# A change to a kernel

A Trainium2 kernel in Tile. Each change is traced through the code before it is run; then its result is given, and at the end why.

## The kernel

This version passes the check below. Parts that the changes do not touch are left out, as marked.

~~~python
from collections import deque
from contextlib import ExitStack
import concourse.bass as bass
import concourse.tile as tile
from concourse import mybir
from concourse.masks import make_identity, make_upper_triangular
from concourse._compat import with_exitstack
F32 = mybir.dt.float32
BF16 = mybir.dt.bfloat16
I32 = mybir.dt.int32
AF = mybir.ActivationFunctionType
ALU = mybir.AluOpType
AX = mybir.AxisListType
PSUM = bass.MemoryType.PSUM
P = 128
TS = 16
SC = 4
NS = 2
# ... lines 19 to 35 left out
):
    nc = tc.nc
    B, T, D = x.shape
    G3 = w_ih.shape[1]
    E = w_gate.shape[1]
    IM = w_down.shape[1]
    ISH = w_sh_down.shape[0]
    NQ = D // P
    NB = T // TS
    NSH = ISH // IM
    NF = IM // P
    assert B * TS == P and D == 512 and G3 == 3 * D and IM == 256 and ISH % IM == 0
    NTOK = B * T
    NT = (2 * NTOK - E) // P + E
    NM = NTOK // P
    NW = NQ + NF
    assert NT <= P and E * NW == 2 * 2 * 3 * NQ
    const = ctx.enter_context(tc.tile_pool(name="const", bufs=1))
    wts = ctx.enter_context(tc.tile_pool(name="wts", bufs=1))
    xpool = ctx.enter_context(tc.tile_pool(name="xpool", bufs=3))
    state = ctx.enter_context(tc.tile_pool(name="state", bufs=1))
    two = ctx.enter_context(tc.tile_pool(name="two", bufs=2))
    three = ctx.enter_context(tc.tile_pool(name="three", bufs=3))
    dram = ctx.enter_context(tc.tile_pool(name="dram", bufs=1, space=bass.MemoryType.DRAM))
    ps_gru = ctx.enter_context(tc.tile_pool(name="ps_gru", bufs=1, space=PSUM))
    ps_mm = ctx.enter_context(tc.tile_pool(name="ps_mm", bufs=3, space=PSUM))
    ps_o = ctx.enter_context(tc.tile_pool(name="ps_o", bufs=2, space=PSUM))
    ctx.enter_context(tc.manual_schedule())
    x_tiles = {}
    NG = 4
    turns = [(j, c, slice(32 * j + TS * c, 32 * j + TS * (c + 1))) for j in range(4) for c in range(2)]
    def load_x(k):
        xt = xpool.tile([P, NG, P], F32, tag="x", name=f"x_{k}")
        v = x.rearrange("(g c) t (j m) -> j c t g m", c=2, j=4)
        for j, c, ps in turns:
            nc.sync.dma_start(xt[ps], v[j, c, k * TS : (k + 1) * TS])
        x_tiles[k] = xt
    def load_x_plain(k):
        xt = xpool.tile([P, D], F32, tag="x", name=f"x_{k}")
        nc.sync.dma_start(xt, x[:, k * TS : (k + 1) * TS, :])
        x_tiles[k] = xt
    def by_state(w):
        v = w.rearrange("(j q i) n -> j i q n", j=4, i=32)
        return [(slice(32 * j, 32 * j + 32), v[j]) for j in range(4)]
    we = wts.tile([P, E, NW, D], F32, name="we")
    wih = we[:, E - 2 : E].rearrange("p e w n -> p (e w n)").rearrange("p (q n) -> p q n", q=NQ)
    whh = we[:, E - 4 : E - 2].rearrange("p e w n -> p (e w n)").rearrange("p (q n) -> p q n", q=NQ)
    bias = const.tile([P, G3], F32, name="bias")
    bias_h = we[:, 0, 0:2].rearrange("p w n -> p (w n)")
    load_x_plain(0)
    for q in range(NQ):
        if q == NQ - 1:
            nc.sync.dma_start(bias, b_ih.partition_broadcast(P))
            nc.sync.dma_start(bias_h, b_hh[0 : 2 * D].partition_broadcast(P))
# ... lines 90 to 92 left out
    for g in (0, 2, 1):
        cols = slice(g * D, (g + 1) * D)
        nc.sync.dma_start(whh[:, :, cols], w_hh_v[:, :, cols])
    load_x(2)
    h = state.tile([P, NQ, 32], F32, name="h")
    nc.vector.memset(h, 0.0)
    h0v = h0.rearrange("b (q j i) -> b j q i", q=NQ, j=4)
    for j in range(4):
        nc.scalar.dma_start(h[32 * j : 32 * j + B], h0v[:, j])
    nc.scalar.activation(const.tile([P, 1], F32, name="warm"), h[:, 0, B : B + 1], AF.Sigmoid)
    wg = wts.tile([P, NQ, 32], F32, name="wg")
    nc.vector.memset(wg, 0.0)
    wsu = [wts.tile([P, NQ, 2, IM], F32, name=f"wsu_{c}") for c in range(NSH)]
    wsd = [wts.tile([P, NF, D], F32, name=f"wsd_{c}") for c in range(NSH)]
    loads = deque()
    def load(*parts):
        def issue():
            for tile_, src in parts:
                nc.gpsimd.dma_start(tile_, src)
        loads.append(issue)
    def load_shared():
        load((wg[:, :, 0:E], w_gate.rearrange("(q p) e -> p q e", p=P)))
        up = w_sh_gate_up.rearrange("d (two c f) -> two c d f", two=2, f=IM)
        down = w_sh_down.rearrange("(c f p) n -> c p f n", p=P, f=NF)
        for c in range(NSH):
            for two_i in range(2):
                src = up[two_i, c].rearrange("(q p) f -> p q f", p=P)
                for qs in (slice(0, NQ // 2), slice(NQ // 2, NQ)):
                    load((wsu[c][:, qs, two_i, :], src[:, qs]))
            for f in range(NF):
                load((wsd[c][:, f, :], down[c][:, f, :]))
    def load_expert(e):
        for ps, src in by_state(w_gate_up[e]):
            load((we[ps, e, 0:NQ, :], src))
# ... lines 127 to 134 stand in the diff
    make_identity(nc, ident)
    banks = {g: ps_gru.tile([P, D], F32, name=f"ps_{g}") for g in "rnz"}
    for bank in banks.values():
        nc.tensor.matmul(
            bank[:, 0:P], seeds[0][:, 0, 0:P], seeds[0][:, 0, 0:P], start=True, stop=True
        )
    xT_of = {}
    def turn_x_plain(k):
        ps = ps_o.tile([P, NQ, P], F32, tag="po", name=f"xTp_{k}")
        xt = x_tiles.pop(k)
        for q in range(NQ):
            nc.tensor.transpose(ps[:, q, :], xt.rearrange("p (m q) -> p q m", q=NQ)[:, q], ident)
        xT_of[k] = two.tile([P, NG, NQ, 32], F32, tag="xrT", name=f"xT_{k}")
        nc.vector.tensor_copy(
# ... lines 149 to 155 stand in the diff
    ones = const.tile([P, P], BF16, name="ones")
    nc.gpsimd.memset(ones, 1.0)
    before = const.tile([P, E, E], F32, name="before")
    upto = const.tile([P, E, E], F32, name="upto")
    nc.gpsimd.memset(before, 0.0)
    nc.gpsimd.memset(upto, 0.0)
    for e in range(E):
        if e:
            nc.gpsimd.memset(before[:, e, 0:e], 1.0)
        nc.gpsimd.memset(upto[:, e, 0 : e + 1], 1.0)
    def counting(name, n, base, step, channel):
        i = const.tile([P, n], I32, name=f"{name}_i")
        nc.gpsimd.iota(i, [[step, n]], base=base, channel_multiplier=channel)
        f = const.tile([P, n], F32, name=name)
        nc.vector.tensor_copy(f, i)
        return f
    part = counting("part", 1, 0, 0, 1)
# ... lines 173 to 177 left out
    seq_i = const.tile([P, 1], I32, name="seq_i")
    nc.gpsimd.iota(seq_i, [[0, 1]], base=0, channel_multiplier=1)
    nc.vector.tensor_scalar(seq_i, seq_i, TS.bit_length() - 1, None, ALU.arith_shift_right)
    nc.vector.tensor_scalar(seq_i, seq_i, T - TS, None, ALU.mult)
    nc.vector.tensor_tensor(row_of, row_of, seq_i, ALU.add)
    said_0 = const.tile([P, E, 2], F32, name="said_0")
    said = [const.tile([P, 2, 2], F32, name=f"said_{i}") for i in range(1, 3)]
    sel = const.tile([P, E], F32, name="sel")
    nc.vector.tensor_reduce(
        sel, ident.rearrange("p (q x) -> p x q", q=4)[:, 0:E, :], AX.X, ALU.add
    )
    gi = const.tile([P, 4, 3, P], F32, name="gi")
    gi_dram = [
        [
            dram.tile([4, B, TS, P], F32, name=f"gid_n_{i}"),
            dram.tile([4, B, TS, 2 * P], F32, name=f"gid_rz_{i}"),
        ]
        for i in range(NB)
    ]
    b_hn = b_hh[2 * D : G3].rearrange("(q j i) -> j q i", q=NQ, j=4)
    for j in range(4):
        nc.gpsimd.dma_start(
# ... lines 200 to 205 stand in the diff
    lanes = we[:, 1, 1, 0:P].bitcast(I32)
    nc.gpsimd.iota(lanes, [[T, B], [1, TS]], base=0, channel_multiplier=0)
    nc.vector.memset(vacant[:, :, 1], 0.0)
    nc.vector.tensor_copy(vacant[:, :, 0], lanes)
    load((listed[0 : E * NM], vacant), (listed[E * NM : E * NM + 1], vacant[0:1]))
    spare = deque()
    def for_transposes(shape, name):
        spare.rotate(-1)
# ... lines 214 to 219 stand in the diff
            xT.rearrange("p g q s -> p (g q s)"), x_tiles.pop(k).rearrange("p g (i q) -> p g q i", q=NQ)
        )
        xT_of[k] = xT
        if k + 1 < NB:
            load_x(k + 1)
    def multiply(ps, lhs, rhs, start, stop):
        for c in range(4):
            nc.tensor.matmul(
                ps[32 * c : 32 * c + 32],
                lhs(c),
                rhs,
                start=start,
                stop=stop,
                skip_group_check=True,
# ... lines 234 to 255 stand in the diff
                lambda c: xT_of[k][:, c, q, :],
                wih[:, q, g * D + cols.start : g * D + cols.stop],
                start=(q == 0 and cols.start == 0),
                stop=(q == NQ - 1 and cols.stop == D),
            )
# ... lines 261 to 266 stand in the diff
                by_group(bias[:, g * D : (g + 1) * D]),
                ALU.add,
            )
            if g > 0:
                to = gi_dram[k][g % 2].rearrange("j b t n -> (b t) j n")
                projected.add((k, "rzn"[g]))
                by = nc.sync if k else nc.scalar
                if g == 1:
                    by.dma_start(to.rearrange("p j (a n) -> p j a n", a=2), gi[:, :, 0:2, :])
                else:
                    by.dma_start(to, gi[:, :, 2, :])
        return [
            matmul_piece(lambda cols, q=q: issue(q, cols), end if q == NQ - 1 else None)
# ... lines 280 to 306 stand in the diff
        return hc_of[k // 2][:, NG * (k % 2) : NG * (k % 2) + NG]
    def step(n):
        k, t = divmod(n, TS)
        c, ts = divmod(n, SC)
        hT, new = states[n % NH], states[(n + 1) % NH][:, :, 0:B]
        for g, bank in banks.items():
            a = "rzn".index(g)
            for q in range(NQ):
                for j in range(4):
                    nc.tensor.matmul(
                        bank[32 * j : 32 * j + B, 0:P].rearrange("b (k i) -> b k i", k=NQ),
                        hT[:, q, 0:B],
                        whh_v[:, q, a, j, :],
                        start=False,
                        stop=(q == NQ - 1),
                        skip_group_check=True,
                    )
# ... lines 324 to 354 stand in the diff
    lg_of, rank_of, any_of, places_of, chosen, weight_of = {}, {}, {}, {}, {}, {}
    count = const.tile([P, E], BF16, name="count")
    def choose(k):
        hc = hc_of_block(k)
        ps = ps_mm.tile([P, P + E], F32, tag="mm", name=f"lgp_{k}")
        for q in range(NQ):
            nc.tensor.matmul(
                ps[32 * q : 32 * q + 32, 0:P], wg[:, q, :], hc[:, :, q, :], start=True, stop=True
            )
        parts = two.tile([P, P], F32, tag="parts", name=f"parts_{k}", bufs=1)
        nc.scalar.copy(parts, ps[:, 0:P])
        lg_of[k] = ps, parts
    def sum_logits(k):
        ps, parts = lg_of[k]
        multiply(ps[:, P : P + E], columns(parts), sel, start=True, stop=True)
        lg = two.tile([P, E], F32, tag="lg", name=f"lg_{k}")
        nc.scalar.copy(lg, ps[:, P : P + E])
        lg_of[k] = lg
    def order_experts(k):
        lg = lg_of[k]
        of_j = lg.unsqueeze(1).broadcast_to([P, E, E])
        of_e = lg.unsqueeze(2).broadcast_to([P, E, E])
        gt = two.tile([P, E, E], F32, tag="gt", name=f"gt_{k}", bufs=1)
        eq = two.tile([P, E, E], F32, tag="eq", name=f"eq_{k}", bufs=1)
        nc.vector.tensor_tensor(gt, of_j, of_e, ALU.is_gt)
        nc.vector.tensor_tensor(eq, of_j, of_e, ALU.is_equal)
        nc.vector.tensor_tensor(eq, eq, before, ALU.mult)
        nc.vector.tensor_tensor(gt, gt, eq, ALU.add)
        rank = two.tile([P, E], F32, tag="rank", name=f"rank_{k}")
        nc.vector.tensor_reduce(rank, gt, AX.X, ALU.add)
        rank_of[k] = rank
    def weigh(k):
        lg, rank = lg_of.pop(k), rank_of.pop(k)
        ch = two.tile([P, 2, E], F32, tag="ch", name=f"ch_{k}")
        for i in range(2):
            nc.vector.tensor_scalar(ch[:, i, :], rank, float(i), None, ALU.is_equal)
        any_ = two.tile([P, E], BF16, tag="any", name=f"any_{k}")
        nc.vector.tensor_tensor(any_, ch[:, 0, :], ch[:, 1, :], ALU.add)
        any_of[k] = any_
        gap8 = two.tile([P, E], F32, tag="gap8", name=f"gap8_{k}")
        nc.vector.tensor_tensor(gap8, ch[:, 0, :], ch[:, 1, :], ALU.subtract)
        nc.vector.tensor_tensor(gap8, gap8, lg, ALU.mult)
        gap = two.tile([P, 1], F32, tag="gap", name=f"gap_{k}")
        nc.vector.tensor_reduce(gap, gap8, AX.X, ALU.add)
        w2 = two.tile([P, 2], F32, tag="w2", name=f"w2_{k}")
        nc.scalar.activation(w2[:, 0:1], gap, AF.Sigmoid)
        nc.scalar.activation(w2[:, 1:2], gap, AF.Sigmoid, scale=-1.0)
        chosen[k] = ch
        weight_of[k] = w2
    def weigh_all(k):
        ch, w2 = chosen.pop(k), weight_of.pop(k)
        comb = said_0[:, :, 1]
        nc.vector.tensor_scalar(comb, ch[:, 0, :], w2[:, 0:1], None, ALU.mult)
        nc.vector.scalar_tensor_tensor(comb, ch[:, 1, :], w2[:, 1:2], comb, ALU.mult, ALU.add)
# ... lines 409 to 420 stand in the diff
            last = two.tile([P, E], F32, tag="last", name="last", bufs=1)
            nc.vector.tensor_scalar(last, any_, ahead, behind, ALU.mult, ALU.add)
            pl = two.tile([P, E], I32, tag="pl_0", name="pl_0", bufs=1)
            nc.vector.tensor_tensor(pl, place, last, ALU.add)
            nc.vector.tensor_copy(count, any_)
        else:
            ch, w2 = chosen.pop(k), weight_of.pop(k)
            nc.vector.tensor_tensor(ch, ch, place.unsqueeze(1).broadcast_to([P, 2, E]), ALU.mult)
            plf = two.tile([P, 2], F32, tag="plf", name=f"plf_{k}")
            nc.vector.tensor_reduce(plf, ch, AX.X, ALU.add)
            pl = two.tile([P, 2], I32, tag="pl", name=f"pl_{k}")
            nc.vector.tensor_copy(pl, plf)
            nc.vector.tensor_scalar(
                said[k % 2][:, :, 0], row_of.broadcast_to([P, 2]), float(k * TS), None, ALU.add
            )
            nc.vector.tensor_copy(said[k % 2][:, :, 1], w2)
            nc.vector.tensor_tensor(count, count, any_, ALU.add)
        places_of[k] = pl
    def enter(k, i):
        pl = places_of[k]
        nc.gpsimd.indirect_dma_start(
            out=listed.rearrange("r p v -> (r p) v"),
            out_offset=bass.IndirectOffsetOnAxis(ap=pl[:, i : i + 1], axis=0),
            in_=(said[k % 2] if k else said_0)[:, i, :],
            in_offset=None,
        )
    def send_rows(k):
        hr = two.tile([P, NG, P], F32, tag="y", name=f"hr_{k}")
        nc.vector.transpose(
            hr.rearrange("p g m -> p (g m)"), hc_of_block(k).rearrange("p g q s -> p (g q s)")
        )
        v = rows.rearrange("(g c) t (j m) -> j c t g m", c=2, j=4)
        for j, c, ps in turns:
            nc.sync.dma_start(v[j, c, k * TS : (k + 1) * TS], hr[ps])
    laid = {}
    def small(shape, tag, dtype=F32):
        return two.tile([P, *shape], dtype, tag=tag, name=tag, bufs=1)
    def lay_tiles(part_no):
        if part_no == 0:
            ps = ps_mm.tile([P, E], F32, tag="mm", name="cntp")
            nc.tensor.matmul(ps, ones, count, start=True, stop=True)
            cnt = small([E], "cnt")
            nc.vector.tensor_copy(cnt, ps)
            more = small([E, NM], "parts")
            nc.vector.tensor_tensor(
                more,
                cnt.unsqueeze(2).broadcast_to([P, E, NM]),
                full.unsqueeze(1).broadcast_to([P, E, NM]),
                ALU.is_gt,
            )
            nt = small([E], "nte")
            nc.vector.tensor_reduce(nt, more, AX.X, ALU.add)
            ee = small([E, E], "ee")
            nc.vector.tensor_tensor(ee, upto, nt.unsqueeze(1).broadcast_to([P, E, E]), ALU.mult)
            cum = small([E], "cum")
            nc.vector.tensor_reduce(cum, ee, AX.X, ALU.add)
            past = small([E], "past")
            nc.vector.tensor_scalar(past, cum, part, None, ALU.is_le)
            ex = small([1], "ex")
            nc.vector.tensor_reduce(ex, past, AX.X, ALU.add)
            spread = small([NT + 1], "spread", BF16)
            nc.vector.tensor_scalar(spread[:, 0:NT], ident[:, 0:NT], ex, None, ALU.mult)
            nc.vector.tensor_tensor(spread[:, NT:], ident[:, 0:1], cum[:, E - 1 : E], ALU.mult)
            nc.vector.tensor_tensor(past, past, nt, ALU.mult)
            no = small([1], "no")
            nc.vector.tensor_reduce(no, past, AX.X, ALU.add)
            nc.vector.tensor_tensor(no, part, no, ALU.subtract)
            nc.vector.scalar_tensor_tensor(no, ex, float(NM), no, ALU.mult, ALU.add)
            at = small([1], "at", I32)
            nc.vector.tensor_scalar(at, no, float(E * NM), None, ALU.min)
            got = small([P, 2], "nT")
            nc.gpsimd.indirect_dma_start(
                out=got.rearrange("i p v -> i (p v)"),
                out_offset=None,
                in_=listed.rearrange("r p v -> r (p v)"),
                in_offset=bass.IndirectOffsetOnAxis(ap=at, axis=0),
            )
            laid.update(spread=spread, got=got)
        elif part_no == 1:
            ps = ps_mm.tile([P, NT + 1], F32, tag="mm", name="exp")
            nc.tensor.matmul(ps, ones, laid["spread"], start=True, stop=True)
            steer = small([NT + 1], "steer", I32)
            nc.vector.tensor_scalar(steer[:, 0:NT], ps[:, 0:NT], float(E - 1), None, ALU.min)
            nc.vector.tensor_copy(steer[:, NT:], ps[:, NT:])
            laid["steer"] = steer
        else:
            ps = for_transposes([2, P], "listp")
            for v in range(2):
                nc.tensor.transpose(ps[:, v, :], laid["got"][:, :, v], ident)
            row = small([NT], "row", I32)
            nc.vector.tensor_copy(row, ps[:, 0, 0:NT])
            share = small([NT], "share")
            nc.vector.tensor_copy(share, ps[:, 1, 0:NT])
            laid.update(row=row, share=share)
# ... lines 515 to 520 stand in the diff
        def up(q):
            if q == 0:
                box["ps"] = ps_mm.tile([P, 2 * IM], F32, tag="mm", name=f"gu_{name}")
            nc.tensor.matmul(box["ps"], lhs(q), w_up(q), start=(q == 0), stop=(q == NQ - 1))
            if q == NQ - 1:
                up_end()
        def up_end():
            box["act"] = three.tile([P, IM], F32, tag="act", name=f"act_{name}")
            gated(box["ps"], box["act"])
        def turn():
            ps = for_transposes([NF, P], f"actTp_{name}")
            for f in range(NF):
                nc.tensor.transpose(ps[:, f, :], box["act"][:, f * P : (f + 1) * P], ident)
            actT = two.tile([P, NF, P], F32, tag="again", name=f"actT_{name}")
            nc.scalar.copy(actT, ps)
            box["actT"] = actT
        def down(f):
            done(f, box["actT"][:, f, :], w_down_(f))
        return (
            [before_],
            [lambda q=q: up(q) for q in range(NQ)],
# ... lines 542 to 548 stand in the diff
    def shared_unit(m, u, n):
        c, f = divmod(u, NF)
        box = {}
        def up(two_i, qs):
            if two_i == 0 and qs[0] == 0:
                box["ps"] = ps_mm.tile([P, 2, 2 * P], F32, tag="mm", name=f"gu_s{u}_{m}")
            for q in qs:
                for g in range(4):
                    fs = slice(f * P + 32 * g, f * P + 32 * g + 32)
                    nc.tensor.matmul(
                        box["ps"][32 * g : 32 * g + 32, two_i, :],
                        wsu[c][:, q, two_i, fs],
                        hc_of[m][:, :, q, :],
                        start=(two_i == 0 and q == 0),
                        stop=(q == NQ - 1),
# ... lines 564 to 582 stand in the diff
                columns(box["act"][:, b * P : (b + 1) * P]),
                wsd[c][:, f, cols],
                start=(u == 0 and cols.start == 0),
# ... lines 586 to 594 stand in the diff
        )
    xr_of = {}
    def fetch_rows(i):
        if i < NT:
            xr_of[i] = xpool.tile([P, D], F32, tag="x", name=f"xr_{i}")
            nc.gpsimd.indirect_dma_start(
                out=xr_of[i],
                out_offset=None,
                in_=rows.rearrange("b t d -> (b t) d"),
                in_offset=bass.IndirectOffsetOnAxis(ap=laid["row"][:, i : i + 1], axis=0),
            )
    def tile_unit(i):
        box = {}
        def before_():
            ps = for_transposes([NQ, P], f"xrTp_{i}")
            xr = xr_of.pop(i)
            for q in range(NQ):
                nc.tensor.transpose(ps[:, q, :], xr[:, q * P : (q + 1) * P], ident)
            xrT = two.tile([P, NQ, P], F32, tag="xrT", name=f"xrT_{i}")
            nc.scalar.copy(xrT, ps)
            box["xrT"] = xrT
            if i + 2 not in (always, always + 1):
                fetch_rows(i + 2)
        def weights(w):
            if "e" not in box:
                box["e"] = nc.values_load(
                    laid["steer"][0:1, i : i + 1],
                    engines=(mybir.EngineType.PE,),
                    min_val=0,
                    max_val=E - 1,
                )
            return we[:, bass.ds(box["e"], 1), w, :].rearrange("p o n -> p (o n)")
        def done(f, lhs, rhs):
            if f == 0:
                box["y"] = ps_mm.tile([P, D], F32, tag="mm", name=f"yp_{i}")
            nc.tensor.matmul(box["y"], lhs, rhs, start=(f == 0), stop=(f == NF - 1))
            if f == NF - 1:
                y = two.tile([P, D], F32, tag="y", name=f"y_{i}")
                nc.vector.tensor_scalar(
                    y, box["y"], laid["share"][:, i : i + 1], None, ALU.mult
                )
                nc.gpsimd.indirect_dma_start(
                    out=out.rearrange("b t d -> (b t) d"),
                    out_offset=bass.IndirectOffsetOnAxis(
                        ap=laid["row"][:, i : i + 1], axis=0
                    ),
                    in_=y,
                    in_offset=None,
                    compute_op=ALU.add,
                )
        return unit(
            f"t{i}",
            box,
            lambda q: box["xrT"][:, q, :],
            lambda q: weights(q),
            lambda f: weights(NQ + f),
            done,
            before_,
        )
    queue = deque()
    under_way = {"up": None, "turn": None}
    down_later = deque()
    def feed_shared(m, u):
        up, down = shared_unit(m, u, NSH * NF)
        queue.extend(up)
        down_later.append(down)
        if len(down_later) > 2:
            queue.extend(down_later.popleft())
    def run_tile(stages):
        last, oldest = under_way["up"], under_way["turn"]
        ups = last[1] if last else []
        for work in [
            *(stages[0] if stages else []),
            *ups[: NQ // 2],
            *(oldest[2] if oldest else []),
            *ups[NQ // 2 :],
            *(oldest[3] if oldest else []),
        ]:
            work()
        under_way.update(up=stages, turn=last)
    nc.vector.transpose(states[0].rearrange("p q b -> p (q b)"), h.rearrange("p q i -> p (q i)"))
    nc.vector.tensor_tensor(bias[:, 0 : 2 * D], bias[:, 0 : 2 * D], bias_h, ALU.add)
# ... lines 677 to 683 stand in the diff
    projections = deque()
    for k in range(1, NB):
# ... lines 686 to 764 stand in the diff
        (22 * MM, lambda k: fetch_rows(0)), (22 * MM, lambda k: fetch_rows(1)),
    ]
    for u in range(NSH * NF):
        feed_shared(k // 2, u)
    while down_later:
        queue.extend(down_later.popleft())
    spent = 0.0
    while queue or routing:
# ... lines 773 to 781 stand in the diff
    tiles = nc.values_load(laid["steer"][0:1, NT : NT + 1], min_val=1, max_val=NT)
    def run_tiles(first, last):
        for i in range(first, last):
            run_tile(tile_unit(i))
        for _ in range(2):
            run_tile(None)
        assert not any(under_way.values())
    always = NTOK * 2 // P + 3
    run_tiles(0, always)
    with tc.If(tiles > always):
        fetch_rows(always)
        fetch_rows(always + 1)
        run_tiles(always, NT)
_INS = [
    "x", "cond_2048", "L0_cond_W_ih", "L0_cond_W_hh", "L0_cond_b_ih", "L0_cond_b_hh",
# ... lines 797 to 799 left out
def kernel(**inputs):
# ... lines 801 to 807 left out
    for name in _INS:
        a = _np.ascontiguousarray(inputs[name])
        arrays[f"in_{name}_dram"] = a
        args.append(nc.dram_tensor(f"in_{name}_dram", a.shape, _mybir.dt.from_np(a.dtype), kind="ExternalInput").ap())
    for i, (shape, dtype) in enumerate(_OUTS):
        dt = _mybir.dt.from_np(_np.dtype(dtype))
        args.append(nc.dram_tensor(f"out_{i}_dram", shape, dt, kind="ExternalOutput").ap())
# ... lines 815 to 818 left out
~~~

## The check

Each version is built for the chip and then run in the instruction-level simulator with its race detector on. The run must end, and the outputs must be finite and agree with the reference within bounds. A version can fail by a data race, a semaphore race, a deadlock, NaN or inf, wrong values, a read of memory that it has not written, or a refusal by the build. The simulator fills memory that was never written with NaN and refuses most reads of bytes that still belong to an earlier tile. Tile gives a tile its slot at its first write; tiles of one tag take their slots in the order in which the code first writes them, while other ready work may be reordered; a deadlock over slots is found when the kernel is built.

## Change 1, to the kernel above

~~~diff
--- before.py
+++ after.py
@@ -127,8 +127,8 @@
         for f in range(NF):
             load((we[:, e, NQ + f, :], w_down[e, f * P : (f + 1) * P, :]))
     seeds = [const.tile([P, SC, 2 * P], F32, name=f"seeds_{i}") for i in range(NS)]
-    seeds_n = const.tile([P, SC, P], F32, name="seeds_n")
-    seed_hn = const.tile([P, P], F32, name="seed_hn")
+    seeds_n = [const.tile([P, SC, P], F32, name=f"seeds_n_{i}") for i in range(NS)]
+    seed_hn = we[:, 0, 2, 0:P]
     states = [const.tile([P, NQ, 32], F32, name=f"hT_{i}") for i in range(NH)]
     nc.vector.memset(seeds[0], 0.0)
     ident = const.tile([P, P], F32, name="ident")
@@ -149,7 +149,7 @@
             xT_of[k].rearrange("p g q s -> p q g s"), ps.rearrange("p q (g s) -> p q g s", g=NG)
         )
     turn_x_plain(0)
-    for st in [seed_hn, *seeds[1:], seeds_n, *states]:
+    for st in [seed_hn, *seeds[1:], *states]:
         nc.vector.memset(st, 0.0)
     tri = const.tile([P, P], BF16, name="tri")
     make_upper_triangular(nc, tri, val=1.0, diag=False)
@@ -200,6 +200,8 @@
             seed_hn[32 * j : 32 * j + B].rearrange("b (q i) -> b q i", q=NQ),
             b_hn[j].partition_broadcast(B),
         )
+    for tile_ in seeds_n:
+        nc.gpsimd.tensor_copy(tile_, seed_hn.unsqueeze(1).broadcast_to([P, SC, P]))
     rows = dram.tile([B, T, D], F32, name="rows")
     listed = dram.tile([E * NM + 1, P, 2], F32, name="listed")
     vacant = we[:, 1, 0].rearrange("p (l v) -> p l v", v=2)[:, 0:P]
@@ -214,6 +216,7 @@
         n = shape[0] * (shape[1] if len(shape) > 1 else 1)
         bank = spare[0][:, 0:n]
         return bank if len(shape) == 1 else bank.rearrange("p (a b) -> p a b", b=shape[1])
+    turned_x = {}
     def transpose_x(k):
         xT = two.tile([P, NG, NQ, 32], F32, tag="xrT", name=f"xT_{k}")
         nc.vector.transpose(
@@ -234,22 +237,45 @@
             )
     def columns(t_):
         return lambda c: t_[:, 32 * c : 32 * c + 32]
-    MM, TR = 0.86, 0.12
-    HALVES = (slice(0, D // 2), slice(D // 2, D))
+    WINDOW = 1.1
+    afterwards = deque()
+    class Piece:
+        def __init__(self, issue, end=None, parts=NQ, cost=1, size=P):
+            self.issue, self.end, self.parts, self.cost, self.size = issue, end, parts, cost, size
+            self.done = 0
+        def left(self):
+            return (self.parts - self.done) * self.cost
+        def run(self, room):
+            a, b = self.done, self.parts
+            if room is not None:
+                b = min(b, a + int(room / self.cost + 0.5))
+            if b > a or self.parts == 0:
+                self.issue(slice(a * self.size, b * self.size))
+            self.done = b
+            if b == self.parts and self.end is not None:
+                self.end()
+            return (b - a) * self.cost
     def matmul_piece(issue, end=None):
-        def part(cols, last):
-            issue(cols)
-            if last and end is not None:
-                end()
-        return (
-            MM,
-            lambda: part(slice(0, D), True),
-            [(MM / 2, lambda i=i: part(HALVES[i], i == 1)) for i in range(2)],
-        )
+        return Piece(issue, end)
+    def afterward(cost, work):
+        item = [cost, work]
+        afterwards.append(item)
+        def needed():
+            while item in afterwards:
+                afterwards.popleft()[1]()
+        return needed
+    def catch_up(room):
+        while afterwards and (room is None or afterwards[0][0] <= room):
+            cost, work = afterwards.popleft()
+            work()
+            if room is not None:
+                room -= cost
     def project(k, g):
         box = {}
         def issue(q, cols):
             if q == 0 and cols.start == 0:
+                if k in turned_x:
+                    turned_x.pop(k)()
                 box["ps"] = ps_mm.tile([P, D], F32, tag="mm", name=f"gip_{k}_{g}")
             multiply(
                 box["ps"][:, cols],
@@ -261,6 +287,8 @@
         def by_group(t_):
             return t_.rearrange("p (q j i) -> p j q i", q=NQ, j=4)
         def end():
+            added[k, g] = afterward(0.66, add_bias)
+        def add_bias():
             nc.vector.tensor_tensor(
                 gi[:, :, g, :].rearrange("p j (q i) -> p j q i", q=NQ),
                 by_group(box["ps"]),
@@ -280,27 +308,28 @@
             for q in range(NQ)
         ]
     projected = set()
+    added = {}
     def load_seeds(c, of="nz"):
         k, o = divmod(c * SC, TS)
         steps = slice(o, o + SC)
         for g in of:
             assert (k, g) in projected
-            tile_, src = (seeds_n, gi_dram[k][0]) if g == "n" else (seeds[c % NS], gi_dram[k][1])
+            tile_, at_row, src = (
+                (seeds_n[c % NS], B, gi_dram[k][0]) if g == "n" else (seeds[c % NS], 0, gi_dram[k][1])
+            )
             for j in range(4):
                 by = nc.sync if c else nc.scalar
-                by.dma_start(tile_[32 * j : 32 * j + B], src[j, :, steps, :])
-    def turn_seeds(c):
-        nT_of[c] = two.tile([P, SC, NQ, 32], F32, tag="nT", name=f"nT_{c}", bufs=1)
-        nc.vector.transpose(
-            nT_of[c].rearrange("p t q b -> p (t q b)"), seeds_n.rearrange("p t a -> p (t a)")
-        )
-    nT_of = {}
+                row = 32 * j + at_row
+                by.dma_start(tile_[row : row + B], src[j, :, steps, :])
     def open_gate(n, g):
         if n >= T:
             return
         c, t = divmod(n, SC)
-        src = {"r": seeds[c % NS][:, t, 0:P], "z": seeds[c % NS][:, t, P : 2 * P], "n": seed_hn}
-        nc.scalar.copy(banks[g][:, 0:P], src[g])
+        if g == "n":
+            src = seeds_n[c % NS][:, t]
+        else:
+            src = seeds[c % NS][:, t].rearrange("p (a n) -> p a n", a=2)[:, "rz".index(g)]
+        nc.scalar.copy(banks[g][:, 0:P], src)
     whh_v = whh.rearrange("p q (a k j i) -> p q a j k i", a=3, k=NQ, j=4)
     hc_of = {}
     def hc_of_block(k):
@@ -324,31 +353,26 @@
         def turned(g):
             gT = state.tile([P, NQ, 32], F32, tag=f"{g}T", name=f"{g}T_{n}")
             nc.vector.transpose(gT.rearrange("p a b -> p (a b)"), banks[g][:, 0:P])
-            return gT[:, :, 0:B]
-        def made(name):
-            return state.tile([P, NQ, B], F32, tag=name, name=f"{name}_{n}")
-        gr = turned("r")
-        r = made("r")
-        nc.scalar.activation(r, gr, AF.Sigmoid)
+            return gT
+        r = turned("r")[:, :, 0:B]
+        nc.scalar.activation(r, r, AF.Sigmoid)
         open_gate(n + 1, "r")
-        gn = turned("n")
-        nt = made("nt")
-        nc.vector.tensor_tensor(nt, gn, r, ALU.mult)
+        nT = turned("n")
+        nc.vector.tensor_tensor(r, nT[:, :, 0:B], r, ALU.mult)
         open_gate(n + 1, "n")
-        nc.vector.tensor_tensor(nt, nT_of[c][:, ts, :, 0:B], nt, ALU.add)
-        nn = made("nn")
-        nc.scalar.activation(nn, nt, AF.Tanh)
-        gz = turned("z")
-        z = made("z")
-        nc.scalar.activation(z, gz, AF.Sigmoid)
+        nc.vector.tensor_tensor(r, nT[:, :, B : 2 * B], r, ALU.add)
+        nn = r
+        nc.scalar.activation(nn, nn, AF.Tanh)
+        z = turned("z")[:, :, 0:B]
+        nc.scalar.activation(z, z, AF.Sigmoid)
         open_gate(n + 1, "z")
-        hn = made("hn")
+        hn = state.tile([P, NQ, B], F32, tag="hn", name=f"hn_{n}")
         nc.vector.tensor_tensor(hn, hT[:, :, 0:B], nn, ALU.subtract)
         nc.vector.tensor_tensor(hn, z, hn, ALU.mult)
         nc.vector.tensor_tensor(new, nn, hn, ALU.add)
         if t == 0 and k % 2 == 0:
             hc_of[k // 2] = two.tile([P, 2 * NG, NQ, 32], F32, tag="hc", name=f"hc_{k // 2}")
-        nc.gpsimd.tensor_copy(
+        nc.scalar.copy(
             hc_of_block(k).rearrange("p g q (c t) -> p q g c t", t=TS)[:, :, :, :, t],
             new.rearrange("p q (g c) -> p q g c", c=2),
         )
@@ -409,12 +433,15 @@
         nc.vector.tensor_scalar(
             said_0[:, :, 0], row_of.broadcast_to([P, E]), 0.0, None, ALU.add
         )
-    def give_places(k):
-        any_ = any_of.pop(k)
+    def count_places(k):
+        any_ = any_of[k]
         ps = ps_mm.tile([P, E], F32, tag="mm", name=f"posp_{k}")
         multiply(ps, columns(tri), any_, start=True, stop=(k == 0))
         if k:
             multiply(ps, columns(ones), count, start=False, stop=True)
+        places_of[k] = ps
+    def give_places(k):
+        any_, ps = any_of.pop(k), places_of.pop(k)
         place = two.tile([P, E], F32, tag="place", name=f"place_{k}")
         nc.vector.tensor_tensor(place, ps, first_place, ALU.add)
         if k == 0:
@@ -515,6 +542,8 @@
     po_of = {}
     def gated(ps, act):
         nc.scalar.activation(act, ps[:, 0:IM], AF.Sigmoid)
+        weighted(ps, act)
+    def weighted(ps, act):
         nc.vector.tensor_tensor(act, ps[:, 0:IM], act, ALU.mult)
         nc.vector.tensor_tensor(act, ps[:, IM : 2 * IM], act, ALU.mult)
     def unit(name, box, lhs, w_up, w_down_, done, before_):
@@ -542,7 +571,7 @@
             [turn],
             [lambda f=f: down(f) for f in range(NF)],
         )
-    again = {}
+    again, summed = {}, {}
     def load_again(k):
         again[k] = two.tile([P, D], F32, tag="again", name=f"again_{k}")
         nc.sync.dma_start(again[k], x[:, k * TS : (k + 1) * TS, :])
@@ -564,19 +593,19 @@
                         skip_group_check=True,
                     )
             if two_i == 1 and qs[-1] == NQ - 1:
-                box["act"] = three.tile([P, 2 * P], F32, tag="act", name=f"act_s{u}_{m}")
-                gated(box["ps"].rearrange("p two t -> p (two t)"), box["act"])
+                act = three.tile([P, 2 * P], F32, tag="act", name=f"act_s{u}_{m}")
+                ps = box["ps"].rearrange("p two t -> p (two t)")
+                nc.scalar.activation(act, ps[:, 0:IM], AF.Sigmoid)
+                box["act"] = act
+                box["gated"] = afterward(0.9, lambda: weighted(ps, act))
         def up_piece(two_i):
-            half = NQ // 2
-            parts = (range(half), range(half, NQ))
-            return (
-                MM,
-                lambda: up(two_i, range(NQ)),
-                [(MM / 2, lambda qs=qs: up(two_i, qs)) for qs in parts],
-            )
+            return Piece(lambda qs: up(two_i, range(qs.start, qs.stop)), cost=2, size=1)
         def down(b, cols):
             k = 2 * m + b
+            box["gated"]()
             if u == 0 and cols.start == 0:
+                if k - 2 in summed:
+                    summed.pop(k - 2)()
                 po_of[k] = ps_o.tile([P, D], F32, tag="po", name=f"po_{k}")
             multiply(
                 po_of[k][:, cols],
@@ -586,9 +615,11 @@
                 stop=(u == n - 1 and cols.stop == D),
             )
             if u == n - 1 and cols.stop == D:
-                xt = again.pop(k)
-                nc.vector.tensor_tensor(xt, po_of.pop(k), xt, ALU.add)
-                nc.sync.dma_start(out[:, k * TS : (k + 1) * TS, :], xt)
+                summed[k] = afterward(0.66, lambda: add_up(k))
+        def add_up(k):
+            xt = again.pop(k)
+            nc.vector.tensor_tensor(xt, po_of.pop(k), xt, ALU.add)
+            nc.sync.dma_start(out[:, k * TS : (k + 1) * TS, :], xt)
         return (
             [up_piece(two_i) for two_i in range(2)],
             [matmul_piece(lambda cols, b=b: down(b, cols)) for b in range(2)],
@@ -677,7 +708,8 @@
     first = [project(0, g) for g in range(3)]
     for q in range(NQ):
         for g in range(3):
-            first[g][q][1]()
+            first[g][q].run(None)
+    catch_up(None)
     load_seeds(0, "z")
     load_seeds(0, "n")
     load_shared()
@@ -686,79 +718,83 @@
         for g in range(3):
             projections.extend(project(k, g))
             if g == 1 and k + 1 < NB:
-                projections.append((0, lambda k=k: transpose_x(k + 1)))
+                projections.append(
+                    Piece(lambda _: None, lambda k=k: turn_x_afterwards(k + 1), parts=0)
+                )
+    def turn_x_afterwards(k):
+        turned_x[k] = afterward(0.75, lambda: transpose_x(k))
     turn_x_plain(1)
     for _ in range(NQ + NQ // 2):
-        projections.popleft()[1]()
-    turn_seeds(0)
+        projections.popleft().run(None)
+    catch_up(None)
     load_seeds(1)
     for g in banks:
         open_gate(0, g)
     for k in range(NB):
         at = {}
-        def when(t, cost, work):
-            at.setdefault(t, []).append((cost, work))
+        def when(t, cost, busy, work):
+            at.setdefault(t, []).append((cost, busy, work))
         if k > 0:
             steps_ = (
-                (choose, 0.25), (sum_logits, 0.25), (order_experts, 0), (weigh, 0),
-                (give_places, 0.25), (send_rows, 0),
-            )
-            for t, (f, cost) in enumerate(steps_):
-                when(t, cost, lambda f=f, k=k: f(k - 1))
+                (choose, 1, 0), (sum_logits, 0.5, 0), (order_experts, 0, 1.2), (weigh, 0, 1.0),
+                (count_places, 0.5, 0), (give_places, 0, 1.2), (send_rows, 0, 0.75),
+            )
+            for t, (f, cost, busy) in enumerate(steps_):
+                when(t, cost, busy, lambda f=f, k=k: f(k - 1))
             if k == 1:
-                when(4, 0, lambda k=k: weigh_all(k - 1))
+                when(4, 0, 0.7, lambda k=k: weigh_all(k - 1))
             for i in range(2 if k > 1 else E):
-                when(5 + i if k > 1 else 5 + 4 * i // 3, 0, lambda k=k, i=i: enter(k - 1, i))
+                when(6 + i if k > 1 else 5 + 4 * i // 3, 0, 0, lambda k=k, i=i: enter(k - 1, i))
         if k > 1 and k % 2:
             for b in (3, 2):
-                when(6, 0, lambda k=k, b=b: load_again(k - b))
+                when(6, 0, 0, lambda k=k, b=b: load_again(k - b))
         if k == 2:
             for e in range(E - 4):
                 load_expert(e)
         if k == NB - 1:
             for e in (E - 2, E - 1):
                 load_expert(e)
-        quota = 33 * MM if k < 2 else sum(p[0] for p in projections) / max(1, NB - 1 - k)
+        quota = 33 * NQ if k < 2 else sum(p.left() for p in projections) / max(1, NB - 1 - k)
         while projections and quota > 0:
-            quota -= projections[0][0]
+            quota -= projections[0].left()
             queue.append(projections.popleft())
         assert k == NB - 1 or len(projections) <= 13 * (NB - 2 - k), "the next block's are made"
         if k > 1:
             half = NSH * NF // 2
             for u in range(half):
                 feed_shared(k // 2 - 1, half * (k % 2) + u)
-        over = 0.0
+        all_of_it = sum(p.left() for p in queue)
+        all_of_it += sum(cost for pieces in at.values() for cost, _, _ in pieces)
+        spent = 0.0
         for t in range(TS):
             n = k * TS + t
             step(n)
-            if (n + 1) % SC == 0 and n + 1 < T:
-                turn_seeds((n + 1) // SC)
-                if (n + 1) // SC + NS - 1 < T // SC:
-                    load_seeds((n + 1) // SC + NS - 1)
-            for _, work in at.get(t, ()):
+            if (n + 1) % SC == 0 and n + 1 < T and (n + 1) // SC + NS - 1 < T // SC:
+                load_seeds((n + 1) // SC + NS - 1)
+            room = WINDOW
+            for cost, busy, work in at.get(t, ()):
                 work()
+                spent += cost
+                room -= busy
+            catch_up(room)
             if loads and (k < 2 or k == NB - 1 or t % 2):
                 loads.popleft()()
-            later_on = sum(cost for s, pieces in at.items() if s >= t for cost, _ in pieces)
-            room = (sum(p[0] for p in queue) + later_on) / (TS - t) - over
-            room -= sum(cost for cost, _ in at.get(t, ()))
-            while queue and (room > 0.25 * MM or queue[0][0] == 0):
-                if len(queue[0]) > 2 and room < 0.75 * MM:
-                    queue.extendleft(reversed(queue.popleft()[2]))
-                piece = queue.popleft()
-                piece[1]()
-                room -= piece[0]
-            over = -room if t < TS - 1 else 0.0
-        while queue:
-            queue.popleft()[1]()
+            due = all_of_it * (t + 1) / TS
+            while queue and (queue[0].left() == 0 or due - spent >= 0.5 * queue[0].cost):
+                spent += queue[0].run(due - spent)
+                if queue[0].left() == 0:
+                    queue.popleft()
+        assert not queue
+    catch_up(None)
     spare.extend(banks.values())
     k = NB - 1
     assert not loads
     for e in (E - 4, E - 3):
         load_expert(e)
+    MM = NQ
     routing = [
-        (0, choose), (MM, sum_logits), (2 * MM, order_experts), (2 * MM, weigh), (5 * MM, give_places),
-        (5 * MM, lambda k: enter(k, 0)), (5 * MM, lambda k: enter(k, 1)), (6 * MM, send_rows),
+        (0, choose), (MM, sum_logits), (2 * MM, order_experts), (2 * MM, weigh),
+        (5 * MM, count_places), (5 * MM, give_places), (5 * MM, lambda k: enter(k, 0)), (5 * MM, lambda k: enter(k, 1)), (6 * MM, send_rows),
         (7 * MM, lambda k: lay_tiles(0)), (8 * MM, lambda k: load_again(k - 1)),
         (8 * MM, load_again), (14 * MM, lambda k: lay_tiles(1)),
         (22 * MM, lambda k: lay_tiles(2)),
@@ -773,9 +809,8 @@
         while routing and (spent >= routing[0][0] or not queue):
             routing.pop(0)[1](k)
         if queue:
-            piece = queue.popleft()
-            piece[1]()
-            spent += piece[0]
+            spent += queue.popleft().run(None)
+            catch_up(None)
         if loads:
             loads.popleft()()
     assert not loads
~~~

### Trace

1. Hunks in order.
   - `seeds_n` becomes two tiles, and `seed_hn` becomes a view `we[:, 0, 2, 0:P]`. The memset list drops `seeds_n`, and GpSimd copies fill both new tiles.
   - `turned_x`, `Piece`, `afterward` and `catch_up` appear, and piece costs change from multiples of 0.86 to 1 or 2 a part.
   - `project` defers its bias add, and `added` appears.
   - `load_seeds` writes n at row `32*j + B`. `turn_seeds` is gone, and `open_gate` seeds n from `seeds_n`.
   - `step` computes in place in the `rT` and `zT` tiles. The `hc` copy moves from GpSimd to ScalarE.
   - `give_places` splits off `count_places`.
   - Shared units defer `weighted` and `add_up` (pools ps_mm, ps_o, tags act and again).
   - The block loop has new budgets. The final loop sets `MM = NQ` and runs pieces with `run(None)`.

2. Sizes. `B * TS == P` gives B = 8. NQ = 4, IM = 256, NF = 2, NW = 6, and `E * NW == 48` gives E = 8. The values of T and NSH are not printed.

3. Who owns the bytes of `seed_hn`? `bias_h` is `we[:, 0, 0:2]`, and `lanes` and `vacant` lie in expert 1. `whh` is experts 4 and 5, `wih` experts 6 and 7. Slot 2 of expert 0 is free until `load_expert(0)` at k = 2. The memset covers all 128 partitions, the DMA fills rows 32j..32j+7, and the GpSimd copies (SBUF to SBUF, legal) read it before k = 2.

4. Does the n gate still receive its two terms apart? `seeds_n` rows 32j..32j+7 hold b_hn, rows +8..+15 are loaded with the projection, and the rest is zero. ScalarE copies all 128 rows into bank n. The matmuls write only `bank[32 * j : 32 * j + B, 0:P]`, so rows +8..+15 keep the projection. The Trainium skill (PSUM) says ScalarE writes leave `has_written` alone, so the bits set by the opening matmul remain and the b_hn rows accumulate. The 32×32 transpose puts rows 0..7 in `nT[:, :, 0:B]` and rows 8..15 in `nT[:, :, B : 2 * B]`. The arithmetic is the old one.

5. Seed slots. After n = 3, `load_seeds(2)` writes slot 0, and step 3 has already opened step 4 from slot 1. After n = 7, chunk 3 goes to slot 1, whose last read was in step 6. No early overwrite occurs. The r/z view `(a n)` with a = 2 selects the same columns as before.

6. In-place gates. `nn` is the `rT` tile. Its last reader is the add into `new`, on VectorE, and the next `turned("r")` comes later on VectorE. The ScalarE copy into `hc` has three free dims in SBUF.

7. Space in bytes per partition: seeds_n +2048, seed_hn −512, tag nT in `two` from 2048 to 1024 (`got` remains) −1024, r/nt/nn/z at 128 each −512. The net is 0.

8. Pieces. `Piece.run` with room 0.5 or more issues at least one part. For parts = 0 with room at −1 or above, `int(room + 0.5)` is at least 0, so `b` stays 0 and `end` is called. Slices start at column 0 with start=True, which clears the bank's bits, and later slices overwrite. At t = 15, `due` equals the whole sum, so the queue empties.

9. Deferred bias adds. `projected.add` now happens in `add_bias`. Block 1's remaining six pieces are 24 units at about 8 a step, so they end by t = 2 or 3, and block 1's seeds are first asked for at t = 11. `turned_x.pop(k)()` forces the transpose before the first matmul on it.

10. ps_mm has three slots. In block k ≥ 2, steps 2, 3, 5 and 6 leave room below 0.66, so nothing is caught up there. Take nine project pieces and NSH = 4 as a sample, about 7.4 units a step. At t = 5 the live tiles are one pending gip, one half-made gip and gu_s0: three. At t = 7 they are the half-made gip, gu_s0 pending and gu_s1: three. The sample fits with nothing to spare. Other sizes cannot be settled from the printed lines.

11. ps_o and act. `summed.pop(k - 2)()` issues the sum before the bank is reused. `box["gated"]()` precedes the down matmuls, and down of u−3 is issued before act u. These close.

12. Tag `again` has two slots. In the last phase (k = NB − 1) they hold again[k−3] and again[k−2], loaded at t = 6 of that block. Their sums come with the down pieces of the previous m's last unit. Two units wait in `down_later`, so the queue begins: up0 (2 pieces), down n−2 (2), up1 (2), down n−1 (2).

13. Old accounting: every piece cost MM. down n−1 finished at 8 MM, both sums were issued by then, and `(8 * MM, load_again)` followed. The threshold matched exactly.

14. New accounting: MM = 4, threshold 32. An up piece is `Piece(..., cost=2, size=1)` with 4 parts, so `run(None)` returns 8. `spent` goes 8, 16 (up0), 20, 24 (down n−2), 32 (first piece of up1). At the next loop top `spent >= routing[0][0]` holds for 32, and the entries up to both `load_again` run. down n−1, which creates `summed[k-3]` and `summed[k-2]`, ends only at 48. `catch_up(None)` cannot help, since those items are not queued yet.

15. What does the early load wait for? `again[k−1]` needs a third slot, and both slots are live. Freeing one needs `add_up`: the VectorE add and then `nc.sync.dma_start(out[...], xt)`, which reads the tile. That DMA stands on the same SP queue behind `nc.sync.dma_start(again[k], ...)`. The load waits for the store's completion, and the store cannot issue until the load has. In program order, which `tc.manual_schedule()` appears to ask for, this is a cycle for any NB and NSH the kernel accepts. Only a scheduler lifting the store and its down matmuls over the load would escape.

16. Remaining places. `count_places` at 5 MM is followed directly by `give_places`. lay_tiles(0) at 28 units follows send_rows at 24. `gated` for expert tiles is unchanged in effect.

17. Weighing. The GRU rewrite, the seed layout, the space and the PSUM flags hold. ps_mm pressure is a possible slot deadlock. The certain disorder is the final `load_again` pair, issued 16 units before the tiles in both `again` slots get their last readers. The forecast is a slot deadlock found when the kernel is built, with the remaining doubt resting on how far the builder may reorder the SP queue.

Verdict before the run: it deadlocks (chance of passing: 20 in 100).

### Result

The version deadlocked.

~~~text
DeadlockException: Deadlock detected!
Tile gu_s4_0_5020 (needed by I-5021, InstMatmult from kernel.py::587) is waiting for a slot of tag 'mm' of pool 'ps_mm' (bufs=3); all of that tag's slots are held by gip_8_0_4748, gip_8_1_4933, posp_2_5005.
If the tiles on a line above must be live at the same time, raise bufs= for their tag or give some of them another tag.
  line 850, in kernel: with _tile.TileContext(nc) as tc:
~~~

## Trying a fix

Unit 4 with posp_2 places the message in block 3. Likely nine project pieces come first there: three finish gip_7_2, four make gip_8_0, two half-make gip_8_1. Steps 2 and 3 leave room -0.1 and 0.1, below 0.66, so the finished add of gip_7_2 waits. At t = 4 `count_places` opens posp_2, and `catch_up(1.1)` affords only gip_7_2's add. gu_s4_0 then meets pending gip_8_0, half-made gip_8_1 and posp_2, which `give_places` reads at t = 5. The change's deferred `add_bias` sets this off; its split of `give_places` adds the third holder. Openers must run deferred readers when three slots are held; counting holders keeps other deferrals. Trace steps 12 to 15 show another early request: `load_again` at 32 units, though its slots' last readers come at 48.

~~~diff
--- before.py
+++ after.py
@@ -271,4 +271,10 @@
             if room is not None:
                 room -= cost
+    held = []
+    def mm_tile(shape, name):
+        while afterwards and len(held) > 2:
+            afterwards.popleft()[1]()
+        held.append(name)
+        return ps_mm.tile(shape, F32, tag="mm", name=name)
     def project(k, g):
         box = {}
@@ -277,5 +283,5 @@
                 if k in turned_x:
                     turned_x.pop(k)()
-                box["ps"] = ps_mm.tile([P, D], F32, tag="mm", name=f"gip_{k}_{g}")
+                box["ps"] = mm_tile([P, D], f"gip_{k}_{g}")
             multiply(
                 box["ps"][:, cols],
@@ -290,4 +296,5 @@
             added[k, g] = afterward(0.66, add_bias)
         def add_bias():
+            held.remove(f"gip_{k}_{g}")
             nc.vector.tensor_tensor(
                 gi[:, :, g, :].rearrange("p j (q i) -> p j q i", q=NQ),
@@ -381,5 +388,5 @@
     def choose(k):
         hc = hc_of_block(k)
-        ps = ps_mm.tile([P, P + E], F32, tag="mm", name=f"lgp_{k}")
+        ps = mm_tile([P, P + E], f"lgp_{k}")
         for q in range(NQ):
             nc.tensor.matmul(
@@ -391,4 +398,5 @@
     def sum_logits(k):
         ps, parts = lg_of[k]
+        held.remove(f"lgp_{k}")
         multiply(ps[:, P : P + E], columns(parts), sel, start=True, stop=True)
         lg = two.tile([P, E], F32, tag="lg", name=f"lg_{k}")
@@ -436,5 +444,5 @@
     def count_places(k):
         any_ = any_of[k]
-        ps = ps_mm.tile([P, E], F32, tag="mm", name=f"posp_{k}")
+        ps = mm_tile([P, E], f"posp_{k}")
         multiply(ps, columns(tri), any_, start=True, stop=(k == 0))
         if k:
@@ -443,4 +451,5 @@
     def give_places(k):
         any_, ps = any_of.pop(k), places_of.pop(k)
+        held.remove(f"posp_{k}")
         place = two.tile([P, E], F32, tag="place", name=f"place_{k}")
         nc.vector.tensor_tensor(place, ps, first_place, ALU.add)
@@ -581,5 +590,5 @@
         def up(two_i, qs):
             if two_i == 0 and qs[0] == 0:
-                box["ps"] = ps_mm.tile([P, 2, 2 * P], F32, tag="mm", name=f"gu_s{u}_{m}")
+                box["ps"] = mm_tile([P, 2, 2 * P], f"gu_s{u}_{m}")
             for q in qs:
                 for g in range(4):
@@ -598,5 +607,8 @@
                 nc.scalar.activation(act, ps[:, 0:IM], AF.Sigmoid)
                 box["act"] = act
-                box["gated"] = afterward(0.9, lambda: weighted(ps, act))
+                def finish():
+                    held.remove(f"gu_s{u}_{m}")
+                    weighted(ps, act)
+                box["gated"] = afterward(0.9, finish)
         def up_piece(two_i):
             return Piece(lambda qs: up(two_i, range(qs.start, qs.stop)), cost=2, size=1)
@@ -796,6 +808,6 @@
         (0, choose), (MM, sum_logits), (2 * MM, order_experts), (2 * MM, weigh),
         (5 * MM, count_places), (5 * MM, give_places), (5 * MM, lambda k: enter(k, 0)), (5 * MM, lambda k: enter(k, 1)), (6 * MM, send_rows),
-        (7 * MM, lambda k: lay_tiles(0)), (8 * MM, lambda k: load_again(k - 1)),
-        (8 * MM, load_again), (14 * MM, lambda k: lay_tiles(1)),
+        (7 * MM, lambda k: lay_tiles(0)), (12 * MM, lambda k: load_again(k - 1)),
+        (12 * MM, load_again), (14 * MM, lambda k: lay_tiles(1)),
         (22 * MM, lambda k: lay_tiles(2)),
         (22 * MM, lambda k: fetch_rows(0)), (22 * MM, lambda k: fetch_rows(1)),
~~~

Without pending tiles, an opening in the block loop meets at most a half-made projection, one unit under way and one routing tile, the new one included: three slots. Deferred work still runs in its own order, so gi and the DMAs keep their sequence. At 48 units both sums have been issued, and 48 stays below the 56 of lay_tiles(1). No space is added. What remains is a fault elsewhere that the deadlock hid, such as a race in the rewritten step or seeds. Chance of passing: 82 in 100.

The patched version passed the check.

The run confirms that the patched version builds and agrees with the reference; it was not run on a chip. The patch cures the fault: a fourth opening first issues deferred readers. It gives up some deferral when three slots are held, other deferred work ahead in the deque included. The nine pieces were inferred from sizes that are not printed. The move to `12 * MM` follows from the recount but was not tested alone.

## Why change 1 failed

The deciding rule: tiles of one tag are first written in code order and, where each engine keeps code order too, a reader that frees a slot must not wait for anything behind the request for it. It need not stand before the request: by the count above, posp_2 was requested while gip_7_2, gip_8_0 and gip_8_1 held the slots, and the add of gip_7_2, which the code writes after that request, freed one. Issuing deferred readers whenever three slots are held is therefore enough, but more than the rule asks. For `gu_s4_0`, the next readers are those of `give_places` and the add of gip_8_0. Both follow the VectorE transposes of the step at t = 5, which need matmuls that TensorE has behind the unit's first one. That each engine keeps code order here is inferred from the deadlock. Before the change `end()` issued the add itself, and `give_places` opened and read its bank in one call.

The early `load_again` would break the same rule with tag `again` if the SP queue keeps code order, since the stores that free both slots stand behind the loads; no run showed this.

On a chip. The build stops while the instructions are being ordered, so no program exists and nothing reaches a chip.

The trace in hindsight. The outcome was right and the leading cause wrong: step 17 ranks the final `load_again` pair first and leaves `ps_mm` as "a possible slot deadlock".

Step 10 came nearest. Its sample holds for k = 2 (118 units, 7.4 a step, `gu_s0` after `give_places`), but it stopped there. With the same sizes block 3 has 134 units, about 8.4 a step, and its first shared unit opens at t = 4, while the tile of `count_places`, which the step never counts, is live. NSH and the piece count were assumptions.

One small claim in step 8 is false: a room of 0.5 issues at least one part only where a part costs 1. A shared up piece costs 2 a part, and `int(0.5 / 2 + 0.5)` is 0. The block loop's test `due - spent >= 0.5 * queue[0].cost` keeps this harmless.

Steps 14 and 15 recount the order correctly, but the build stopped before that fault could show, and the patched version moves the load to 48 units. The result settles step 10's doubt; how far the builder may reorder the SP queue, the doubt of steps 15 and 17, stays open.

To carry over. When a change postpones the last reader of tiles in a fixed-slot tag, list every allocation of that tag in code order for several consecutive blocks, routing tiles included, and check that for each new one a slot is free or a reader that frees one can run without waiting for work behind the new one.
